# A change to a kernel

A Trainium2 kernel in raw Bass. Each change is traced through the code before it is run; then its result is given, and at the end why.

## The inputs

From the reference program:

~~~python
kernel_name = 'mk_perceiver_d2_seqx_r8_890e76'
~~~

The reference program's inputs, by name, type and shape:

~~~text
x: float32 [32, 64, 256]
ctx_512: float32 [32, 1601, 64]
L0_xattn_Wq: float32 [2048, 256]
L0_xattn_w_kc_q: float32 [16, 128, 192]
L0_xattn_w_kc_kv: float32 [16, 128, 64]
L0_xattn_W_qr: float32 [16, 192, 64]
L0_xattn_W_kr: float32 [16, 64, 64]
L0_xattn_Wo: float32 [256, 2048]
L0_attn_w_qkv: float32 [768, 256]
L0_attn_b_qkv: float32 [768]
L0_attn_w_out: float32 [256, 256]
L0_attn_b_out: float32 [256]
L0_ffn_Wr: float32 [16, 256]
L0_ffn_br: float32 [16]
L0_ffn_W1: float32 [1024, 256]
L0_ffn_W2: float32 [256, 1024]
L1_xattn_Wq: float32 [256, 256]
L1_xattn_Wkv_expand: float32 [512, 64]
L1_xattn_Wout: float32 [256, 256]
L1_attn_Wq: float32 [256, 2048]
L1_attn_bq: float32 [2048]
L1_attn_Wk: float32 [256, 128]
L1_attn_bk: float32 [128]
L1_attn_Wv: float32 [256, 128]
L1_attn_bv: float32 [128]
L1_attn_Wo: float32 [2048, 256]
L1_attn_bo: float32 [256]
L1_ffn_Wr: float32 [256, 8]
L1_ffn_We: float32 [8, 256, 256]
L1_ffn_be: float32 [8, 256]
~~~

## The kernel

This version passes the check below. Parts that the changes do not touch are left out, as marked.

~~~python
from contextlib import ExitStack
import concourse.bass as bass
from concourse import mybir
ALU = mybir.AluOpType
ACT = mybir.ActivationFunctionType
AX = mybir.AxisListType
F32 = mybir.dt.float32
F16 = mybir.dt.float16
I32 = mybir.dt.int32
P = 128
B, S, D = 32, 64, 256
L, DC = 1601, 64
H = 16
TOK = B * S
NT = TOK // P
KT = -(-L // P)
KEYS = KT * P
FULL_P = L // KT
QC = H * S
HH = H // 2
UNITS = 2 * KT
CH = 416
NCH = KEYS // CH
QT = QC // P
MAXES = QT * NCH
MR = 3
RING = 7
GT = 4
NG = NT // GT
GTOK = GT * P
EPS = 1e-5
FIRST_U = (6, 7)
LAST_U = 22
TURN_U = (2, 3)
SUMS_U, SPREAD_U, OUT_U = 8, 11, 15
SLOTS = [[(u, place) for u in range(FIRST_U[j], LAST_U + 1) for place in range(2) if place == 0 or u % 2 == 1] for j in range(2)]
def chunks_in(j, u, place):
    return [n for n in range(MAXES) if SLOTS[j][n * len(SLOTS[j]) // MAXES] == (u, place)]
class Steps:
    def __init__(self, engine, sem, base=0):
        self.engine, self.sem, self.base, self.n = engine, sem, base, 0
    def then(self, instruction, passed=None):
        instruction.then_inc(self.sem, 1)
        self.n += 1
        self.engine.wait_ge(self.sem, self.base + self.n)
        if passed:
            self.engine.sem_inc(passed, 1)
LN_STEPS = 14
def layernorm_rows(dve, steps, x_tiles, out_tiles, stats, mv, half_var, root, work, passed=None):
    n = len(x_tiles)
    for t in range(n - 1):
# ... lines 52 to 68 left out
def part_one(nc, a, x_res, ident, own, own_in):
    with ExitStack() as ctx:
        def sb(name, shape, dt=F32):
            return ctx.enter_context(nc.sbuf_tensor(name, shape, dt))
        def sem(name):
            return ctx.enter_context(nc.semaphore(name))
# ... lines 75 to 81 left out
        q_shift = [sb(f"q_shift{j}", [P, H, S], F16) for j in range(2)]
# ... lines 83 to 87 left out
        def load(sp, b, j):
            src = a["ctx"][bass.ds(b, 1), :, :].rearrange("a l d -> (a l) d")
            sp.dma_start(raw[j][0:FULL_P, :, :], src[0:FULL_P * KT, :].rearrange("(p t) d -> p t d", t=KT)).then_inc(keys_in[j], 16)
            sp.dma_start(raw[j][FULL_P:P, :, :], src[L - (P - FULL_P) * KT:L, :].rearrange("(p t) d -> p t d", t=KT)).then_inc(keys_in[j], 16)
        def load_ahead(sp):
            sp.dma_start(cos[:, :, :], a["cos"]).then_inc(consts_in, 16)
            sp.dma_start(sin[:, :, :], a["sin"]).then_inc(consts_in, 16)
            sp.dma_start(ident16[:, :], a["ident16"]).then_inc(consts_in, 16)
            sp.dma_start(pick[:, :, :], a["pick"]).then_inc(consts_in, 16)
            sp.dma_start(unpick[:, :, :], a["unpick"]).then_inc(consts_in, 16)
            for j in range(2):
                sp.dma_start(k_low[j][DC:P, :], a["k_rows"]).then_inc(consts_in, 16)
                sp.dma_start(q_shift[j][DC:P, :, :], a["q_rows"]).then_inc(consts_in, 16)
            for b in range(2):
                load(sp, b, b)
# ... lines 103 to 115 left out
        held = sb("held", [P, 512])
        inv = sb("inv", [P, P])
        mixed = sb("mixed", [P, HH, 2, S])
        s_bank = [ctx.enter_context(nc.psum_tensor(f"s_bank{k}", [P, 512], F32)) for k in range(2)]
        m_bank = [ctx.enter_context(nc.psum_tensor(f"m_bank{k}", [P, 512], F32)) for k in range(MR)]
        v_bank = ctx.enter_context(nc.psum_tensor("v_bank", [P, 512], F32))
        w_bank = [ctx.enter_context(nc.psum_tensor(f"w_bank{k}", [P, 512], F32)) for k in range(2)]
# ... lines 123 to 125 left out
        query_ready = sem("query_ready")
        query_high = sem("query_high")
        query_low = sem("query_low")
        stacked = sem("stacked")
        turned_ready = sem("turned_ready")
        key_high = sem("key_high")
        key_low = sem("key_low")
        chunk_ready = sem("chunk_ready")
        chunk_max = sem("chunk_max")
        max_steps = sem("max_steps")
        shift_known = sem("shift_known")
        shift_ready = sem("shift_ready")
        shift_placed = sem("shift_placed")
        score_ready = sem("score_ready")
        exp_done = sem("exp_done")
        value_done = sem("value_done")
        held_done = sem("held_done")
        sum_added = sem("sum_added")
        sum_ready = sem("sum_ready")
        inverted = sem("inverted")
        spread_ready = sem("spread_ready")
        doubled = sem("doubled")
        kv_filled = sem("kv_filled")
        norm_done = sem("norm_done")
        out_ready = sem("out_ready")
        x_added = sem("x_added")
        block = ctx.enter_context(nc.Block())
        def walk(engine, first, step):
            first()
            step(0, True, False)
            with engine.Fori(1, NT - 1) as i:
                step(i, False, False)
            step(NT - 1, False, True)
        @block.sync
        def _(sp):
            def step(i, is_first, is_last):
                for j in range(2):
                    if not is_last:
                        sp.wait_ge(rope_done, 2 * i + j + 1)
                        load(sp, 2 * i + j + 2, j)
            load_own(sp, a, own, own_in)
            walk(sp, lambda: None, step)
            sp.wait_ge(own_in, 16 * len(OWN))
        @block.gpsimd
        def _(pool):
            def step(i, is_first, is_last):
                for j in range(2):
                    b = 2 * i + j
                    for k in range(1, KT):
                        pool.wait_ge(exp_done, UNITS * b + 2 * k + 2)
                        if k == 1:
                            if not is_first:
                                pool.wait_ge(sum_ready, b - 1)
                            before = probs[0]
                        else:
                            pool.wait_ge(sum_added, (KT - 1) * b + k - 1)
                            before = sums[j]
                        pool.tensor_tensor(sums[j][:, :, :], before[:, :, :], probs[k % RING][:, :, :], ALU.add).then_inc(sum_added, 1)
            walk(pool, lambda: None, step)
        @block.scalar
        def _(act):
            def query_copy(tile):
                for piece in range(2):
                    act.wait_ge(query_ready, 2 * tile + piece + 1)
                    if not (isinstance(tile, int) and tile == 0):
                        act.wait_ge(stacked, 2 * tile)
                    act.activation(q_hi[:, 4 * piece:4 * piece + 4, :].rearrange("p a t -> p (a t)"), w_bank[piece][:, :], ACT.Copy).then_inc(query_high, 1)
            def key_copy(b, j, n):
                w = min(4 * P, KEYS - 512 * n)
                act.wait_ge(turned_ready, 4 * b + n + 1)
                act.activation(k_high[j][:, 512 * n:512 * n + w], w_bank[n % 2][:, 0:w], ACT.Copy).then_inc(key_high, 1)
            def double(b, j):
                act.wait_ge(rope_done, b + 1)
                act.activation(kv_pair[:, :, 1, :], kv_pair[:, :, 0, :], ACT.Copy).then_inc(doubled, 1)
            def fill_kv(b, j, first_use=False):
                if not first_use:
                    act.wait_ge(value_done, KT * (b - 1))
                act.activation(kv[j][:, :, :], kv_pair[:, :, 0, :], ACT.Copy).then_inc(kv_filled, 1)
            def shift_copy(b, j):
                for c in range(2):
                    act.wait_ge(shift_ready, 2 * b + c + 1)
                    act.activation(q_shift[j][DC:DC + 2, 8 * c:8 * c + 8, :].rearrange("p h s -> p (h s)"), w_bank[c][0:2, :], ACT.Copy).then_inc(shift_placed, 1)
            def first():
                act.wait_ge(consts_in, 16 * 9)
                query_copy(0)
                double(0, 0)
                fill_kv(0, 0, first_use=True)
                for n in range(4):
                    key_copy(0, 0, n)
                shift_copy(0, 0)
            def step(i, is_first, is_last):
                for j in range(2):
                    b = 2 * i + j
                    ahead = not (is_last and j == 1)
                    if ahead:
                        double(b + 1, 1 - j)
                    for u in range(UNITS):
                        k, half = divmod(u, 2)
                        act.wait_ge(score_ready, UNITS * b + u + 1)
                        if half == 0 and not (is_first and j == 0 and k < RING):
                            last = k - RING
                            batch = b
                            if last < 0:
                                last = max(t for t in range(k, KT, RING))
                                batch = b - 1
                            act.wait_ge(value_done, KT * batch + last + 1)
                            act.wait_ge(sum_added, (KT - 1) * batch + max(last, 1))
                        act.activation(probs[k % RING][:, half, :], s_bank[u % 2][:, :], ACT.Exp).then_inc(exp_done, 1)
                        if ahead:
                            if j == 1 and u == 1:
                                query_copy(i + 1)
                            if u == 1:
                                fill_kv(b + 1, 1 - j, first_use=is_first and j == 0)
                            if u == 24:
                                shift_copy(b + 1, 1 - j)
                            if 0 <= u - TURN_U[j] < 4:
                                key_copy(b + 1, 1 - j, u - TURN_U[j])
                    act.wait_ge(value_done, KT * (b + 1))
                    if not (is_first and j == 0):
                        act.wait_ge(norm_done, b)
                    act.activation(held[:, :], v_bank[:, :], ACT.Copy).then_inc(held_done, 1)
            walk(act, first, step)
        @block.vector
        def _(dve):
            def rope(b, j):
                dve.wait_ge(keys_in[j], 32 * ((b - j) // 2 + 1) if isinstance(b, int) else 16 * (b - j) + 32)
                if not (isinstance(b, int) and b == 0):
                    dve.wait_ge(turned_ready, 4 * b)
                    dve.wait_ge(kv_filled, b)
                dve.tensor_tensor(kv_pair[:, :, 0, :], raw[j][:, :, :], cos[:, :, :], ALU.mult).then_inc(rope_products, 1)
                dve.tensor_tensor(turned[:, :, 0:32], raw[j][:, :, 32:64], sin[:, :, 0:32], ALU.mult).then_inc(rope_products, 1)
                dve.tensor_tensor(turned[:, :, 32:64], raw[j][:, :, 0:32], sin[:, :, 32:64], ALU.mult).then_inc(rope_products, 1)
                dve.wait_ge(rope_products, 3 * b + 3)
                dve.tensor_tensor(kv_pair[:, :, 0, :], kv_pair[:, :, 0, :], turned[:, :, :], ALU.add).then_inc(rope_done, 1)
            def query_lows(tile):
                for piece in range(2):
                    dve.wait_ge(query_high, 2 * tile + piece + 1)
                    hi = q_hi[:, 4 * piece:4 * piece + 4, :].rearrange("p a t -> p (a t)")
                    lo = q_lo[:, 4 * piece:4 * piece + 4, :].rearrange("p a t -> p (a t)")
                    dve.tensor_tensor(lo, w_bank[piece][:, :], hi, ALU.subtract).then_inc(query_low, 1)
            def stack(b, j):
                if not (isinstance(b, int) and b < 2):
                    dve.wait_ge(score_ready, UNITS * (b - 1))
                dve.wait_ge(query_low, 2 * (b // 2) + 2 if isinstance(b, int) else b - j + 2)
                for e in range(2):
                    src = slice(DC * e, DC * e + DC)
                    dve.tensor_copy(q_both[j][0:DC, e::2, :], q_hi[src, :, S * j:S * j + S])
                    dve.tensor_copy(q_shift[j][0:DC, e::2, :], q_hi[src, :, S * j:S * j + S])
                    last = dve.tensor_copy(q_both[j][DC:P, e::2, :], q_lo[src, :, S * j:S * j + S])
                last.then_inc(stacked, 1)
            def key_lows(b, j):
                for n in range(4):
                    w = min(4 * P, KEYS - 512 * n)
                    dve.wait_ge(key_high, 4 * b + n + 1)
                    dve.tensor_tensor(k_low[j][0:DC, 512 * n:512 * n + w], w_bank[n % 2][0:DC, 0:w], k_high[j][0:DC, 512 * n:512 * n + w], ALU.subtract).then_inc(key_low, 1)
            def chunk(b, n):
                dve.wait_ge(chunk_ready, MAXES * b + n + 1)
                dve.tensor_reduce(maxes[:, n // NCH, n % NCH:n % NCH + 1], m_bank[n % MR][:, 0:CH], AX.X, ALU.max).then_inc(chunk_max, 1)
            def shift(b):
                dve.wait_ge(chunk_max, MAXES * (b + 1))
                dve.tensor_reduce(neg_max[:, :], maxes[:, :, :], AX.X, ALU.max, negate=True).then_inc(max_steps, 1)
                dve.wait_ge(max_steps, 2 * b + 1)
                dve.tensor_copy(neg_max2[:, :, 0], neg_max[:, :]).then_inc(max_steps, 1)
                dve.wait_ge(max_steps, 2 * b + 2)
                dve.tensor_tensor(neg_max2[:, :, 1], neg_max[:, :], neg_max2[:, :, 0], ALU.subtract).then_inc(shift_known, 1)
            def invert(b):
                dve.wait_ge(sum_ready, b + 1)
                dve.reciprocal(inv[0:QT, :], w_bank[0][0:QT, 0:P]).then_inc(inverted, 1)
            def normalise(b, j, tile):
                dve.wait_ge(spread_ready, b + 1)
                dve.wait_ge(held_done, b + 1)
                if j == 0 and not (isinstance(b, int) and b == 0):
                    dve.wait_ge(out_ready, tile)
                dve.tensor_tensor(mixed[:, :, j, :], held[:, :].rearrange("p (h s) -> p h s", h=HH),
                                  w_bank[1][:, :].rearrange("p (h s) -> p h s", h=HH), ALU.mult).then_inc(norm_done, 1)
            def add_out(tile):
                dve.wait_ge(out_ready, tile + 1)
                xt = x_res[:, bass.ds(tile, 1), :].rearrange("p a d -> p (a d)")
                dve.tensor_tensor(xt, w_bank[0][:, 0:D], xt, ALU.add).then_inc(x_added, 1)
            def first():
                dve.memset(inv[:, :], 0.0).then_inc(const_made, 1)
                dve.wait_ge(consts_in, 16 * 9)
                rope(0, 0)
                query_lows(0)
                stack(0, 0)
                key_lows(0, 0)
                for n in range(MAXES):
                    chunk(0, n)
                shift(0)
                rope(1, 1)
            def step(i, is_first, is_last):
                for j in range(2):
                    b = 2 * i + j
                    ahead = not (is_last and j == 1)
                    behind = not (is_first and j == 0)
                    if ahead:
                        if j == 1:
                            query_lows(i + 1)
                        stack(b + 1, 1 - j)
                        key_lows(b + 1, 1 - j)
                    for u in range(UNITS):
                        if ahead:
                            for n in chunks_in(j, u, 0) + chunks_in(j, u, 1):
                                chunk(b + 1, n)
                        if behind and u == SUMS_U:
                            invert(b - 1)
                        if behind and u == SPREAD_U:
                            normalise(b - 1, 1 - j, i)
                        if u == OUT_U and j == 0 and not is_first:
                            add_out(i - 1)
                    if ahead:
                        shift(b + 1)
                    if not is_last:
                        rope(b + 2, j)
            walk(dve, first, step)
            invert(B - 1)
            normalise(B - 1, 1, NT - 1)
            add_out(NT - 1)
        @block.tensor
        def _(pe):
            def queries(tile, after):
                for piece in range(2):
                    after(piece)
                    for pair in range(4):
                        for c in range(2):
                            h = 8 * piece + 2 * pair
                            last = pe.matmul(w_bank[piece][:, P * pair:P * pair + P],
                                             to_query[:, c, h:h + 2, :].rearrange("p h d -> p (h d)"),
                                             y_cols[:, c, bass.ds(tile * P, P)], start=(c == 0), stop=(c == 1))
                    last.then_inc(query_ready, 1)
            def turn_keys(b, j, n):
                for t in range(4 * n, min(4 * n + 4, KT)):
                    last = pe.transpose(w_bank[n % 2][:, P * (t % 4):P * (t % 4) + P],
                                        kv_pair[:, t, :, :].rearrange("p a d -> p (a d)"), ident[:, :])
                last.then_inc(turned_ready, 1)
            def chunk(b, j, n, first_batch=False):
                if n >= MR:
                    pe.wait_ge(chunk_max, MAXES * b + n - MR + 1)
                elif not first_batch:
                    pe.wait_ge(chunk_max, MAXES * b)
                g, c = divmod(n, NCH)
                pe.matmul(m_bank[n % MR][:, 0:CH], q_both[j][:, 2 * g:2 * g + 2, :].rearrange("p h s -> p (h s)"),
                          k_high[j][:, CH * c:CH * c + CH], start=True, stop=True).then_inc(chunk_ready, 1)
            def shift_rows(b, j):
                pe.wait_ge(shift_known, b + 1)
                for c in range(2):
                    for g in range(4 * c, 4 * c + 4):
                        last = pe.matmul(w_bank[c][0:2, P * (g % 4):P * (g % 4) + P], neg_max2[:, g, :], ident16[:, :], start=True, stop=True)
                    last.then_inc(shift_ready, 1)
            def score(b, j, u):
                t, half = divmod(u, 2)
                keys = slice(P * t, P * t + P)
                cols = slice(8 * half, 8 * half + 8)
                pe.matmul(s_bank[u % 2][:, :], k_high[j][:, keys], q_both[j][:, cols, :].rearrange("p h s -> p (h s)"), start=True, stop=False)
                pe.matmul(s_bank[u % 2][:, :], k_low[j][:, keys], q_shift[j][:, cols, :].rearrange("p h s -> p (h s)"), start=False, stop=True).then_inc(score_ready, 1)
            def values(b, j, t):
                for half in range(2):
                    last = pe.matmul(v_bank[DC * half:DC * half + DC, :], kv[j][:, t, :], probs[t % RING][:, half, :],
                                     start=(t == 0), stop=(t == KT - 1))
                last.then_inc(value_done, 1)
            def add_keys(b, j):
                pe.wait_ge(sum_added, (KT - 1) * (b + 1))
                for g in range(QT):
                    last = pe.matmul(w_bank[0][0:QT, 0:P], pick[:, g, :], sums[j][:, g // 4, P * (g % 4):P * (g % 4) + P], start=(g == 0), stop=(g == QT - 1))
                last.then_inc(sum_ready, 1)
            def spread_inverse(b):
                pe.wait_ge(inverted, b + 1)
                for g in range(QT // 2):
                    last = pe.matmul(w_bank[1][:, P * g:P * g + P], unpick[:, g, :], inv[:, :], start=True, stop=True)
                last.then_inc(spread_ready, 1)
            def project(tile):
                pe.wait_ge(norm_done, 2 * tile + 2)
                for h in range(HH):
                    last = pe.matmul(w_bank[0][:, 0:D], mixed[:, h, :, :].rearrange("p j s -> p (j s)"), to_out[:, h, :], start=(h == 0), stop=(h == HH - 1))
                last.then_inc(out_ready, 1)
            def first():
                pe.wait_ge(consts_in, 16 * 9)
                queries(0, lambda piece: None)
                pe.wait_ge(doubled, 1)
                for n in range(4):
                    if n < 2:
                        pe.wait_ge(query_low, n + 1)
                    else:
                        pe.wait_ge(key_low, n - 1)
                    turn_keys(0, 0, n)
                pe.wait_ge(key_high, 4)
                pe.wait_ge(stacked, 1)
                for n in range(MAXES):
                    chunk(0, 0, n, first_batch=True)
                pe.wait_ge(key_low, 4)
                shift_rows(0, 0)
                pe.wait_ge(const_made, 1)
            def step(i, is_first, is_last):
                for j in range(2):
                    b = 2 * i + j
                    nb = b + 1
                    ahead = not (is_last and j == 1)
                    behind = not (is_first and j == 0)
                    pe.wait_ge(shift_placed, 2 * b + 2)
                    for u in range(UNITS):
                        if not (is_first and j == 0 and u < 2):
                            pe.wait_ge(exp_done, UNITS * b + u - 1)
                        score(b, j, u)
                        if ahead and j == 1 and u == 0:
                            queries(i + 1, lambda piece: None)
                        if ahead and 0 <= u - TURN_U[j] < 4:
                            n = u - TURN_U[j]
                            if n == 0:
                                pe.wait_ge(doubled, nb + 1)
                            if n < 2:
                                if j == 1:
                                    pe.wait_ge(query_low, 2 * (i + 1) + n + 1)
                            else:
                                pe.wait_ge(key_low, 4 * nb + n - 1)
                            turn_keys(nb, 1 - j, n)
                        if ahead:
                            for n in chunks_in(j, u, 0):
# ... lines 443 to 448 left out
                        if u % 2 == 1 and t >= 1:
                            pe.wait_ge(exp_done, UNITS * b + 2 * t)
                            if t == 1:
                                if behind:
                                    pe.wait_ge(held_done, b)
                                pe.wait_ge(kv_filled, b + 1)
                            values(b, j, t - 1)
# ... lines 456 to 458 left out
                            add_keys(b - 1, 1 - j)
                        if behind and u == SPREAD_U:
                            if ahead:
                                pe.wait_ge(key_low, 4 * nb + 4)
                            spread_inverse(b - 1)
                        if ahead:
                            for n in chunks_in(j, u, 1):
                                if n < NCH:
                                    pe.wait_ge(key_high, 4 * nb + (CH * (n + 1) - 1) // 512 + 1)
                                chunk(nb, 1 - j, n)
                        if u == OUT_U and j == 0 and not is_first:
                            project(i - 1)
                        if ahead and u == 24:
                            if j == 0 and not is_first:
                                pe.wait_ge(x_added, i)
                            elif behind:
                                pe.wait_ge(norm_done, b)
                            shift_rows(nb, 1 - j)
                    pe.wait_ge(exp_done, UNITS * (b + 1))
                    values(b, j, KT - 1)
            walk(pe, first, step)
            pe.wait_ge(norm_done, B - 1)
            add_keys(B - 1, 1)
            spread_inverse(B - 1)
            project(NT - 1)
def fold(nc, a, x_res, ident, to_query, to_out, y_cols, load_ahead):
    HG = 8
    with ExitStack() as ctx:
        def sb(name, shape, dt=F32):
            return ctx.enter_context(nc.sbuf_tensor(name, shape, dt))
        def sem(name):
            return ctx.enter_context(nc.semaphore(name))
        wq = sb("wq", [P, H, D])
        wkc = sb("wkc", [96, 2, H, P])
# ... lines 493 to 504 left out
        bank = [ctx.enter_context(nc.psum_tensor(f"fold_bank{k}", [P, 512], F32)) for k in range(8)]
# ... lines 506 to 522 left out
        FB = 4
        @block.sync
        def _(sp):
            def load_x(g):
                tiles = slice(GT * g, GT * g + GT)
                sp.dma_start(x_res[:, tiles, :], a["x"].rearrange("(t p) d -> p t d", p=P)[:, tiles, :]).then_inc(x_in[g], 16)
            sp.dma_start(wqr[:, :, :], a["wqr"]).then_inc(key_weights_in, 16)
            sp.dma_start(wkr[:, :, :], a["wkr"]).then_inc(key_weights_in, 16)
            sp.dma_start(ident[:, :], a["ident"]).then_inc(ident_in, 16)
            load_x(0)
            sp.dma_start(wkc[:, :, :, :], a["wkc"]).then_inc(wkc_in, 16)
            load_x(1)
            sp.dma_start(wq[:, :, :], a["wq"]).then_inc(wq_in, 16)
            load_x(2)
            load_x(3)
            sp.dma_start(wkv[:, :, :], a["wkv"]).then_inc(out_weights_in, 16)
            sp.dma_start(wo[:, :, :], a["wo"]).then_inc(out_weights_in, 16)
            load_ahead(sp)
        @block.tensor
        def _(pe):
            def turn_rows(g):
                pe.wait_ge(rows_ready, g + 1)
                for c in range(2):
                    if g >= 2:
                        pe.wait_ge(cols_copied, 2 * (g - 2) + c + 1)
                    out = bank[FB + (2 * g + c) % 4]
                    for t in range(GT):
                        last = pe.transpose(out[:, P * t:P * t + P], y[:, g, t, P * c:P * c + P], ident[:, :])
                    last.then_inc(cols_ready, 1)
            pe.wait_ge(key_weights_in, 32)
            n = 0
            def begin():
                if n >= FB:
                    pe.wait_ge(job_copied, n - FB + 1)
                return bank[n % FB]
            for c in range(2):
                for g in range(2):
                    out = begin()
                    for h in range(HG):
                        last = pe.matmul(out[0:96, DC * h:DC * h + DC], wqr[:, HG * g + h, 96 * c:96 * c + 96], wkr[:, HG * g + h, :], start=True, stop=True)
                    last.then_inc(job_ready, 1)
                    n += 1
            pe.wait_ge(wkc_in, 16)
            for g in range(2):
                out = begin()
                pe.wait_ge(job_copied, 4)
                for h in range(HG):
                    for c in range(2):
                        last = pe.matmul(out[:, DC * h:DC * h + DC], wkc[:, c, HG * g + h, :], qr_kr[:, c, HG * g + h, :], start=(c == 0), stop=(c == 1))
                last.then_inc(job_ready, 1)
                n += 1
            pe.wait_ge(ident_in, 16)
            turn_rows(0)
            pe.wait_ge(wq_in, 16)
            for c in range(2):
                for g in range(2):
                    out = begin()
                    pe.wait_ge(job_copied, 6)
                    for h in range(HG):
                        last = pe.matmul(out[:, DC * h:DC * h + DC], wq[:, HG * g + h, P * c:P * c + P], kc_kr[:, HG * g + h, :], start=True, stop=True)
                    last.then_inc(job_ready, 1)
                    n += 1
            turn_rows(1)
            turn_rows(2)
            turn_rows(3)
            pe.wait_ge(out_weights_in, 32)
            for g in range(HH // 2):
                out = begin()
                for h in range(2 * g, 2 * g + 2):
                    for half in range(2):
                        last = pe.matmul(out[DC * half:DC * half + DC, D * (h - 2 * g):D * (h - 2 * g) + D],
                                         wkv[:, HH * half + h, :], wo[:, HH * half + h, :], start=True, stop=True)
                last.then_inc(job_ready, 1)
                n += 1
        @block.scalar
        def _(act):
            def job(n):
                act.wait_ge(job_ready, n + 1)
                src = bank[n % FB][0:dests[n].shape[0], :]
                act.activation(dests[n], src.rearrange("p (h d) -> p h d", d=dests[n].shape[-1]), ACT.Copy).then_inc(job_copied, 1)
            def cols(g):
                for c in range(2):
                    act.wait_ge(cols_ready, 2 * g + c + 1)
                    act.activation(y_cols[:, c, GTOK * g:GTOK * g + GTOK], bank[FB + (2 * g + c) % 4][:, :], ACT.Copy).then_inc(cols_copied, 1)
            for n in range(6):
                job(n)
            cols(0)
            for n in range(6, 10):
                job(n)
            for g in range(1, NG):
                cols(g)
            for n in range(10, len(dests)):
                job(n)
        @block.vector
        def _(dve):
            for g in range(NG):
                dve.wait_ge(x_in[g], 16)
                steps = Steps(dve, ln_steps, LN_STEPS * g)
                last = layernorm_rows(dve, steps, [x_res[:, GT * g + t, :] for t in range(GT)], [y[:, g, t, :] for t in range(GT)],
                                      stats, mv, half_var, root, work)
                assert steps.n == LN_STEPS
                last.then_inc(rows_ready, 1)
PARTS = 5
NB0, TOP0 = 16, 4
NE, TOP1 = 8, 2
HF = 1024
HC = HF // P
HD = D // H
HPC = P // HD
PV = 2 * HD + 2
SM = GT * 2
RANK_STEPS = 5
ATT_STEPS = 4
GATE_STEPS = 6
FFN_BANKS = (2, 3, 4, 7)
XV_BANKS = (7, 2, 3, 4)
XR = 3
def rank_below(dve, steps, logits, n, tri, diff, order, rank, keep, top):
    shape = [P, GT, n, n]
    flat = [t.rearrange("p t i j -> p (t i j)") for t in (diff, order)]
    steps.then(dve.tensor_tensor(diff, logits.unsqueeze(2).broadcast_to(shape), logits.unsqueeze(3).broadcast_to(shape), ALU.subtract))
    steps.then(dve.scalar_tensor_tensor(out=order.rearrange("p t i j -> p t (i j)"), in0=diff.rearrange("p t i j -> p t (i j)"), scalar=0.0,
                                        in1=tri.unsqueeze(1).broadcast_to([P, GT, n * n]), op0=ALU.is_equal, op1=ALU.mult))
    steps.then(dve.scalar_tensor_tensor(out=flat[1], in0=flat[0], scalar=0.0, in1=flat[1], op0=ALU.is_gt, op1=ALU.add))
    steps.then(dve.tensor_reduce(rank, order, AX.X, ALU.add))
    steps.then(dve.tensor_scalar(keep, rank, top - 0.5, None, ALU.is_lt))
def part_two(nc, a, out_dram, x_res, ident, own):
    with ExitStack() as ctx:
        def sb(name, shape, dt=F32):
            return ctx.enter_context(nc.sbuf_tensor(name, shape, dt))
        def sem(name):
            return ctx.enter_context(nc.semaphore(name))
# ... lines 655 to 676 left out
        bank = [ctx.enter_context(nc.psum_tensor(f"bank{k}", [P, 512], F32)) for k in range(8)]
# ... lines 678 to 685 left out
        arrived = {name: sem(name) for name in loads}
        def wait_in(engine, name):
            engine.wait_ge(arrived[name], 16 * len(loads[name]))
        def load_weights(sp):
            for name, pairs in loads.items():
                for dst, source in pairs:
                    sp.dma_start(dst, a[source]).then_inc(arrived[name], 16)
        fold_values(nc, bank, own, att_vo, att_row, load_weights)
        y = [sb(f"y2_{r}", [P, GT, D]) for r in range(2)]
# ... lines 695 to 798 left out
        SCALE = [float(D) ** -0.5, 1.0 / P]
        def x_tile(g, t):
            return x_res[:, bass.ds(g * GT + t, 1), :].rearrange("p a d -> p (a d)")
        def x_tiles(g, t, n):
            return x_res[:, bass.ds(g * GT + t, n), :].rearrange("p a d -> p (a d)")
        @block.sync
        def _(sp):
            def load(g):
                sp.dma_start(ctx_first[:, :, :, :], a["ctx_first"][:, bass.ds(g * 2 * GT, 2 * GT), :, :]).then_inc(first_in, 16)
            def step(i, ahead):
                for r in range(2):
                    if ahead or r == 0:
                        sp.wait_ge(xv_ready, 4 * (2 * i + r) + 4)
                        load(2 * i + r + 1)
                for r in range(2):
                    g = 2 * i + r
                    sp.wait_ge(x_new, 2 * PARTS * i + 2 * PARTS - 1 + r)
                    sp.dma_start(out_dram[bass.ds(g * GTOK, GTOK), :].rearrange("(t p) d -> p t d", p=P), x_res[:, bass.ds(g * GT, GT), :]).then_inc(stored, 16)
            sp.dma_start(pair_v[:, :, :, :], a["pair_v"]).then_inc(pair_v_const, 16)
            load(0)
            with sp.Fori(0, NG // 2 - 1) as i:
                step(i, True)
            step(NG // 2 - 1, False)
            sp.wait_ge(stored, 16 * NG)
        @block.gpsimd
        def _(pool):
            with pool.Fori(0, NG // 2) as i:
                def add_row(s, r):
                    pool.wait_ge(rows_ready, 2 * PARTS * i + 6 * s + r + 1)
                    pool.sem_inc(pool_passed, 1)
                    rows = x_res[:, bass.ds((2 * i + r) * GT, GT), :]
                    pool.tensor_tensor(rows, rows, att_row[s][:, :].unsqueeze(1).broadcast_to([P, GT, D]), ALU.add).then_inc(bias_added, 1)
                def cross_attention(g):
                    wait_in(pool, "cross_in")
                    pool.wait_ge(xk1_copied, g + 1)
                    pool.tensor_tensor(wide_k[1][:, :, :, :], xk1[:, :].rearrange("p (b s) -> p b s", s=S).unsqueeze(2).broadcast_to([P, 2 * GT, HPC, S]),
                                       head_mask[:, :].unsqueeze(1).unsqueeze(3).broadcast_to([P, 2 * GT, HPC, S]), ALU.mult).then_inc(wide1_done, 1)
                    for n in range(SM):
                        pool.wait_ge(xs_max, SM * g + n + 1)
                        pool.tensor_tensor(xs[n % XR][:, :, :], xs[n % XR][:, :, :], xmax[:, n % XR, :].unsqueeze(2).broadcast_to([P, HPC, S]), ALU.subtract).then_inc(xs_shifted, 1)
                for r in range(2):
                    add_row(0, r)
                for r in range(2):
                    cross_attention(2 * i + r)
                for r in range(2):
                    add_row(1, r)
        @block.scalar
        def _(act):
            with act.Fori(0, NG // 2) as i:
                def cols(n):
                    for c in range(2):
                        act.wait_ge(cols_ready, 2 * n + c + 1)
                        act.activation(yt[:, c, :], bank[c][:, :], ACT.Copy).then_inc(cols_copied, 1)
                def attention(s, r):
                    n = 4 * i + 2 * s + r
# ... lines 854 to 861 left out
                    act.wait_ge(vals_ready, 2 * n + 1)
                    act.activation(vals[:, 0:2, :].rearrange("p t d -> p (t d)"), bank[6][:, :], ACT.Copy).then_inc(vals_copied, 1)
                    act.wait_ge(att_steps, ATT_STEPS * n + 3)
                    for t in range(GT):
                        last = act.activation(att_p[:, t, :], masked[:, t, :], ACT.Exp, bias=att_shift[:, t:t + 1], scale=SCALE[s], accum_out=att_sum[:, t:t + 1])
                    last.then_inc(att_exp, 1)
                    act.wait_ge(att_turned, n + 1)
                    act.activation(att_pt[:, :], bank[1][:, :], ACT.Copy).then_inc(att_turned_copied, 1)
                def feed_forward(r):
                    g = 2 * i + r
                    cols(2 * PARTS * i + 2 + r)
                    for c in range(HC):
                        act.wait_ge(hidden_ready, HC * g + c + 1)
                        act.activation(hidden[:, c, :], bank[3 + c % 2][:, :], ACT.Gelu).then_inc(gelu_done, 1)
                        if c == HC - 2:
                            act.wait_ge(keep_turned, g + 1)
                            act.activation(keep_t[:, :], bank[7][0:NB0, :], ACT.Copy).then_inc(keep_copied, 1)
                def cross_attention(r):
                    g = 2 * i + r
                    if r == 0:
                        wait_in(act, "cross_in")
                    act.wait_ge(xk_ready, 2 * g + 2)
                    act.activation(xk1[:, :], bank[6][:, :], ACT.Copy).then_inc(xk1_copied, 1)
                    for h in range(HPC):
                        last = act.activation(wide_k[0][:, :, h, :], bank[5][:, :].rearrange("p (b s) -> p b s", s=S), ACT.Copy, scale=head_mask[:, h:h + 1])
                    last.then_inc(wide0_done, 1)
                    cols(2 * PARTS * i + 4 + r)
                    for c in range(2):
                        act.wait_ge(xq_ready, 2 * g + c + 1)
                        act.activation(xq[:, c, :], bank[c][:, :], ACT.Copy).then_inc(xq_copied, 1)
                    for n in range(SM + 2):
                        if n >= 2:
                            act.wait_ge(xpt_ready, SM * g + n - 1)
                            act.activation(xpt[n % 2][:, :, :].rearrange("p a q -> p (a q)"), bank[4 + n % 2][:, :], ACT.Copy).then_inc(xpt_copied, 1)
                        if n < SM:
                            act.wait_ge(xs_shifted, SM * g + n + 1)
                            act.activation(xp[n % 2][:, :], xs[n % XR][:, :, :].rearrange("p h s -> p (h s)"), ACT.Exp, scale=float(HD) ** -0.5).then_inc(xp_done, 1)
                    act.wait_ge(xot_ready, 2 * g + 1)
                    act.activation(xot[:, 0, :], bank[0][:, :], ACT.Copy).then_inc(xot_by_act, 1)
                def mix_experts(r):
                    g = 2 * i + r
                    cols(2 * PARTS * i + 8 + r)
                    act.wait_ge(gate_shifted, g + 1)
                    act.activation(gate[:, :, :], gate[:, :, :], ACT.Exp).then_inc(gate_exp, 1)
                    act.wait_ge(gate_turned, g + 1)
                    act.activation(gate_t[:, :], bank[7][0:NE, :], ACT.Copy).then_inc(gate_copied, 1)
                for r in range(2):
                    attention(0, r)
# ... lines 910 to 921 left out
                def normalised(part, r):
                    n = 2 * PARTS * i + 2 * part + r
                    g = 2 * i + r
                    if part > 0:
                        dve.wait_ge(x_new, n - 1)
                    dve.sem_inc(dve_passed, 1)
                    last = layernorm_rows(dve, Steps(dve, ln_steps, LN_STEPS * n), [x_tile(g, t) for t in range(GT)], [y[r][:, t, :] for t in range(GT)],
                                          stats, mv, half_var, root, work, passed=dve_passed)
                    last.then_inc(rows_ready, 1)
                def normalise_other(part, r):
                    if r == 0:
                        normalised(part, 1)
                    elif part + 1 < PARTS:
                        normalised(part + 1, 0)
# ... lines 936 to 989 left out
                    def finish(t):
                        dve.wait_ge(xo_ready, 2 * GT * g + 2 * t + 2)
                        pv = bank[6 + t % 2][:, 0:HPC * PV].rearrange("p (a v) -> p a v", v=PV)
                        dve.reciprocal(xinv[:, t, :].rearrange("p (a e) -> p a e", e=2), pv[:, :, 2 * HD:PV]).then_inc(xinv_done, 1)
                        dve.wait_ge(xinv_done, GT * g + t + 1)
                        for e in range(2):
                            last = dve.tensor_tensor(xo[:, t, :].rearrange("p (a e d) -> p a e d", e=2, d=HD)[:, :, e, :], pv[:, :, HD * e:HD * e + HD],
                                                     xinv[:, t, e::2].unsqueeze(2).broadcast_to([P, HPC, HD]), ALU.mult)
                        last.then_inc(xo_done, 1)
# ... lines 999 to 1066 left out
        def _(pe):
            with pe.Fori(0, NG // 2) as i:
                def tile(t):
                    return slice(P * t, P * t + P)
                def cols(part, r):
                    n = 2 * PARTS * i + 2 * part + r
                    pe.wait_ge(rows_ready, n + 1)
                    for c in range(2):
                        for t in range(GT):
                            last = pe.transpose(bank[c][:, tile(t)], y[r][:, t, P * c:P * c + P], ident[:, :])
                        last.then_inc(cols_ready, 1)
                    pe.wait_ge(cols_copied, 2 * n + 2)
                    if part + r > 0:
                        pe.wait_ge(x_new, n)
                def attention(s, r):
# ... lines 1082 to 1086 left out
                    for c in range(lins):
                        for k in range(2):
                            last = pe.matmul(bank[2 + c][:, :], att_w[s][:, k, c, :], yt[:, k, :], start=(k == 0), stop=(k == 1))
                        last.then_inc(lin_ready, 1)
                    def values(tiles):
                        for t in tiles:
                            for k in range(2):
                                last = pe.matmul(bank[6 + t // 2][:, D * (t % 2):D * (t % 2) + D], yt[:, k, tile(t)], att_vo[s][:, k, :], start=(k == 0), stop=(k == 1))
                        last.then_inc(vals_ready, 1)
                    values((0, 1))
                    pe.wait_ge(lin_copied, 12 * i + (8 + 2 * r if s else 4 * r) + lins)
                    parts = lins // 2
                    for t in range(GT):
# ... lines 1100 to 1123 left out
                    def hidden_chunk(c):
                        if c >= 2:
                            pe.wait_ge(gelu_done, HC * g + c - 1)
                        for k in range(2):
                            last = pe.matmul(bank[3 + c % 2][:, :], w1[:, k, P * c:P * c + P], yt[:, k, :], start=(k == 0), stop=(k == 1))
                        last.then_inc(hidden_ready, 1)
                    def hidden_out(c):
                        pe.wait_ge(hidden_masked, HC * g + c + 1)
                        for t, k in enumerate(FFN_BANKS):
                            last = pe.matmul(bank[k][:, 0:D], hidden[:, c, tile(t)], w2[:, c, :], start=(c == 0), stop=(c == HC - 1))
                        if c == HC - 1:
                            last.then_inc(ffn_ready, 1)
                    def spread_blocks(c):
                        pe.matmul(bank[5 + c % 2][:, :], spread[:, c, :], keep_t[:, :], start=True, stop=True).then_inc(spread_ready, 1)
# ... lines 1138 to 1251 left out
OWN = {"wv0": [P, 2, D],
# ... lines 1253 to 1256 left out
def load_own(sp, a, own, own_in):
    for name in OWN:
        sp.dma_start(own[name][tuple(slice(None) for _ in OWN[name])], a[name]).then_inc(own_in, 16)
def fold_values(nc, bank, own, att_vo, att_row, load_weights):
    with ExitStack() as ctx:
        def sb(name, shape, dt=F32):
            return ctx.enter_context(nc.sbuf_tensor(name, shape, dt))
        def sem(name):
            return ctx.enter_context(nc.semaphore(name))
# ... lines 1266 to 1273 left out
        def _(sp):
            load_weights(sp)
        @block.tensor
        def _(pe):
            for c in range(2):
                for k in range(2):
                    last = pe.matmul(bank[0][:, D * c:D * c + D], wv0[:, k, P * c:P * c + P], wo0[:, k, :], start=(k == 0), stop=(k == 1))
            last.then_inc(joined, 1)
            for k in range(2):
                last = pe.matmul(bank[1][:, 0:D], bv0[:, k, :], wo0[:, k, :], start=(k == 0), stop=(k == 1))
            last.then_inc(joined, 1)
            pe.wait_ge(heads_summed, 1)
            for c in range(2):
                last = pe.matmul(bank[2][:, D * c:D * c + D], wv1[:, P * c:P * c + P], wo1_sum[:, :], start=True, stop=True)
            last.then_inc(joined, 1)
            pe.matmul(bank[3][:, 0:D], bv1[:, :], wo1_sum[:, :], start=True, stop=True).then_inc(joined, 1)
        @block.scalar
        def _(act):
            for s in range(2):
                act.wait_ge(joined, 2 * s + 1)
                act.activation(att_vo[s][:, :, :].rearrange("p k d -> p (k d)"), bank[2 * s][:, :], ACT.Copy).then_inc(joined_copied, 1)
        @block.vector
        def _(dve):
            dve.tensor_reduce(wo1_sum[:, :], wo1[:, :, :].rearrange("p h d -> p d h"), AX.X, ALU.add).then_inc(heads_summed, 1)
            for s, bo in enumerate((bo0, bo1)):
                dve.wait_ge(joined, 2 * s + 2)
                dve.tensor_tensor(att_row[s][:, :], bank[2 * s + 1][:, 0:D], bo[:, :], ALU.add).then_inc(rows_made, 1)
def bass_perceiver_two_layers(nc, a, out):
    with ExitStack() as ctx:
        x_res = ctx.enter_context(nc.sbuf_tensor("x_res", [P, NT, D], F32))
        ident = ctx.enter_context(nc.sbuf_tensor("ident", [P, P], F32))
        own = {name: ctx.enter_context(nc.sbuf_tensor(name, shape, F32)) for name, shape in OWN.items()}
        own_in = ctx.enter_context(nc.semaphore("own_in"))
        part_one(nc, a, x_res, ident, own, own_in)
        part_two(nc, a, out, x_res, ident, own)
# ... lines 1309 to 1370 left out
def kernel(**inputs):
# ... lines 1372 to 1377 left out
    for name, v in _layouts({k: _np.asarray(v) for k, v in inputs.items()}).items():
        arrays[f"in_{name}"] = v
        args[name] = nc.dram_tensor(f"in_{name}", v.shape, _mybir.dt.from_np(v.dtype), kind="ExternalInput").ap()
    out = nc.dram_tensor("out", (TOK, D), _mybir.dt.float32, kind="ExternalOutput").ap()
# ... lines 1382 to 1385 left out
~~~

## The check

Each version is built for the chip and then run in the instruction-level simulator with its race detector on. The run must end, and the outputs must be finite and agree with the reference within bounds. A version can fail by a data race, a semaphore race, a deadlock, NaN or inf, wrong values, a read of memory that it has not written, or a refusal by the build. The simulator fills memory that was never written with NaN and refuses most reads of bytes that still belong to an earlier tile.

## Change 1, to the kernel above

~~~diff
--- before.py
+++ after.py
@@ -33,6 +33,9 @@
 LAST_U = 22
 TURN_U = (2, 3)
 SUMS_U, SPREAD_U, OUT_U = 8, 11, 15
+SHIFT_U = 23
+SHIFT_BY_DVE = 1
+HOLD_U = 0
 SLOTS = [[(u, place) for u in range(FIRST_U[j], LAST_U + 1) for place in range(2) if place == 0 or u % 2 == 1] for j in range(2)]
 def chunks_in(j, u, place):
     return [n for n in range(MAXES) if SLOTS[j][n * len(SLOTS[j]) // MAXES] == (u, place)]
@@ -135,7 +138,7 @@
         max_steps = sem("max_steps")
         shift_known = sem("shift_known")
         shift_ready = sem("shift_ready")
-        shift_placed = sem("shift_placed")
+        shift_placed = [sem(f"shift_placed{c}") for c in range(2)]
         score_ready = sem("score_ready")
         exp_done = sem("exp_done")
         value_done = sem("value_done")
@@ -182,6 +185,11 @@
                             before = sums[j]
                         pool.tensor_tensor(sums[j][:, :, :], before[:, :, :], probs[k % RING][:, :, :], ALU.add).then_inc(sum_added, 1)
             walk(pool, lambda: None, step)
+        def shift_copy(engine, b, j, c):
+            engine.wait_ge(shift_ready, 2 * b + c + 1)
+            dst, src = q_shift[j][DC:DC + 2, 8 * c:8 * c + 8, :].rearrange("p h s -> p (h s)"), w_bank[c][0:2, :]
+            op = engine.activation(dst, src, ACT.Copy) if c < 2 - SHIFT_BY_DVE else engine.tensor_copy(dst, src)
+            op.then_inc(shift_placed[c], 1)
         @block.scalar
         def _(act):
             def query_copy(tile):
@@ -201,10 +209,11 @@
                 if not first_use:
                     act.wait_ge(value_done, KT * (b - 1))
                 act.activation(kv[j][:, :, :], kv_pair[:, :, 0, :], ACT.Copy).then_inc(kv_filled, 1)
-            def shift_copy(b, j):
-                for c in range(2):
-                    act.wait_ge(shift_ready, 2 * b + c + 1)
-                    act.activation(q_shift[j][DC:DC + 2, 8 * c:8 * c + 8, :].rearrange("p h s -> p (h s)"), w_bank[c][0:2, :], ACT.Copy).then_inc(shift_placed, 1)
+            def hold(b, first_use=False):
+                act.wait_ge(value_done, KT * (b + 1))
+                if not first_use:
+                    act.wait_ge(norm_done, b)
+                act.activation(held[:, :], v_bank[:, :], ACT.Copy).then_inc(held_done, 1)
             def first():
                 act.wait_ge(consts_in, 16 * 9)
                 query_copy(0)
@@ -212,7 +221,8 @@
                 fill_kv(0, 0, first_use=True)
                 for n in range(4):
                     key_copy(0, 0, n)
-                shift_copy(0, 0)
+                for c in range(2 - SHIFT_BY_DVE):
+                    shift_copy(act, 0, 0, c)
             def step(i, is_first, is_last):
                 for j in range(2):
                     b = 2 * i + j
@@ -231,20 +241,20 @@
                             act.wait_ge(value_done, KT * batch + last + 1)
                             act.wait_ge(sum_added, (KT - 1) * batch + max(last, 1))
                         act.activation(probs[k % RING][:, half, :], s_bank[u % 2][:, :], ACT.Exp).then_inc(exp_done, 1)
+                        if u == HOLD_U and not (is_first and j == 0):
+                            hold(b - 1, first_use=is_first and j == 1)
                         if ahead:
                             if j == 1 and u == 1:
                                 query_copy(i + 1)
                             if u == 1:
                                 fill_kv(b + 1, 1 - j, first_use=is_first and j == 0)
-                            if u == 24:
-                                shift_copy(b + 1, 1 - j)
+                            if u == SHIFT_U:
+                                for c in range(2 - SHIFT_BY_DVE):
+                                    shift_copy(act, b + 1, 1 - j, c)
                             if 0 <= u - TURN_U[j] < 4:
                                 key_copy(b + 1, 1 - j, u - TURN_U[j])
-                    act.wait_ge(value_done, KT * (b + 1))
-                    if not (is_first and j == 0):
-                        act.wait_ge(norm_done, b)
-                    act.activation(held[:, :], v_bank[:, :], ACT.Copy).then_inc(held_done, 1)
             walk(act, first, step)
+            hold(B - 1)
         @block.vector
         def _(dve):
             def rope(b, j):
@@ -312,6 +322,8 @@
                 for n in range(MAXES):
                     chunk(0, n)
                 shift(0)
+                for c in range(2 - SHIFT_BY_DVE, 2):
+                    shift_copy(dve, 0, 0, c)
                 rope(1, 1)
             def step(i, is_first, is_last):
                 for j in range(2):
@@ -335,6 +347,8 @@
                             add_out(i - 1)
                     if ahead:
                         shift(b + 1)
+                        for c in range(2 - SHIFT_BY_DVE, 2):
+                            shift_copy(dve, b + 1, 1 - j, c)
                     if not is_last:
                         rope(b + 2, j)
             walk(dve, first, step)
@@ -421,13 +435,17 @@
                     nb = b + 1
                     ahead = not (is_last and j == 1)
                     behind = not (is_first and j == 0)
-                    pe.wait_ge(shift_placed, 2 * b + 2)
                     for u in range(UNITS):
+                        if u < 2:
+                            pe.wait_ge(shift_placed[u], b + 1)
                         if not (is_first and j == 0 and u < 2):
                             pe.wait_ge(exp_done, UNITS * b + u - 1)
                         score(b, j, u)
+                        if u == 0 and behind:
+                            pe.wait_ge(exp_done, UNITS * b)
+                            values(b - 1, 1 - j, KT - 1)
                         if ahead and j == 1 and u == 0:
-                            queries(i + 1, lambda piece: None)
+                            queries(i + 1, lambda piece: pe.wait_ge(shift_placed[piece], b + 1))
                         if ahead and 0 <= u - TURN_U[j] < 4:
                             n = u - TURN_U[j]
                             if n == 0:
@@ -468,15 +486,15 @@
                                 chunk(nb, 1 - j, n)
                         if u == OUT_U and j == 0 and not is_first:
                             project(i - 1)
-                        if ahead and u == 24:
+                        if ahead and u == SHIFT_U:
                             if j == 0 and not is_first:
                                 pe.wait_ge(x_added, i)
                             elif behind:
                                 pe.wait_ge(norm_done, b)
                             shift_rows(nb, 1 - j)
-                    pe.wait_ge(exp_done, UNITS * (b + 1))
-                    values(b, j, KT - 1)
             walk(pe, first, step)
+            pe.wait_ge(exp_done, UNITS * B)
+            values(B - 1, 1, KT - 1)
             pe.wait_ge(norm_done, B - 1)
             add_keys(B - 1, 1)
             spread_inverse(B - 1)
~~~

### Trace

1. The hunks, in order.
 - New constants: `SHIFT_U = 23`, `SHIFT_BY_DVE = 1`, `HOLD_U = 0`.
 - `shift_placed` becomes two semaphores, one per half c.
 - `shift_copy(engine, b, j, c)` moves to outer scope: c=0 on scalar, c=1 on vector. It reads `w_bank[c][0:2]` and writes `q_shift[j][64:66]`, heads 8c to 8c+7.
 - `hold` takes over the `v_bank` to `held` copy. It runs after exp 0 of the next batch, and once after the walk.
 - Scalar's in-step copy drops from u 24 to 23 and does c=0 only. Its end-of-batch block goes.
 - Vector gains the c=1 copy after each `shift`.
 - Tensor waits on `shift_placed[u]` at u 0 and 1. The last `values` moves behind score 0 of the next batch, `queries` gets a per-piece wait, `shift_rows` moves to u 23, and the final `values` follows the walk.

2. Numbers: KT=13, UNITS=26, MAXES=32, RING=7, KEYS=1664=4*416, QT=8. `values` for t=12 reads `probs[5]`, and `shift_placed[c]` rises once per batch.

3. Operand legality of the vector copy. `dve.tensor_copy(dst, src)` reads one PSUM input, `w_bank[1][0:2,:]`, F32, 512 columns. It writes F16 in SBUF at partitions 64-65. The Trainium skill's PSUM page lets VectorE read PSUM at element alignment, and its 4-byte dtype limit concerns writes into PSUM only. Heads 8 to 15 of one row are 512 contiguous elements. The differing start partitions match in kind the existing `q_both[j][DC:DC + DC...]`-style move in `stack`, which takes `q_lo` at 0 to partition 64. Values are F16 shift parts passed through an identity product and so survive the cast. Legal.

4. Does each score see its own half? Score u=0 uses heads 0:8, placed by c=0, after `pe.wait_ge(shift_placed[0], b + 1)`. Score u=1 uses heads 8:16 after `shift_placed[1]`. For b=0 the copies in `first` give 1 and 1; for b=31, step 30 gives 32 and 32. Later units have passed both waits. Each semaphore has one incrementing engine (scalar for 0, vector for 1), so different increments cannot meet the same count. Closed.

5. May vector overwrite `q_shift[1-j][64:66]` while older scores read it? For batch b+1 the last readers are scores of b-1. `stack(b + 1, ...)` earlier on vector waits `score_ready >= 26*b`, which is all of them. Batches 0 and 1 have no earlier reader, and their initial `q_rows` loads are covered by `consts_in` at 144 in vector's `first`. Closed. On scalar, `score_ready` has been waited to 26*b+24 by then.

6. Bank reuse after the shift copies. Reads of `w_bank[0]` (scalar) and `w_bank[1]` (vector) wait `shift_ready` 2b+1 and 2b+2, so the tensor engine has finished each bank. The next writer before an odd batch other than the last is `queries` at u=0: piece 0 after `shift_placed[0]`, piece 1 through the lambda after `shift_placed[1] >= b+1`; in batch 31, which has no `queries`, the next writers are `add_keys` at u=8 and `spread_inverse` at u=11, after both waits. Without that lambda piece 1 would collide, since `shift_placed[1]` is otherwise awaited only at u=1. Before an even batch the next writers are `turn_keys` n=0 at u=2 and n=1 at u=3, after both waits. Closed by those lines.

7. `shift_rows` at u 23. LAST_U is 22, so all 32 chunks are issued by then, and `shift_known` needs only vector's loop to finish. For j=0 past the first step, `x_added >= i` covers project's output in bank 0; vector's `normalise(b-1)`, which read bank 1, precedes that add in its FIFO. For j=1, `norm_done >= b` covers the spread, and the `invert` read precedes the spread through `inverted`. For step 0, j=0, vector's `key_lows` reads precede the `shift_known` increment in its FIFO. Closed.

8. The delayed `values`. In batch b the tensor engine does score 0, waits `exp_done >= 26*b`, then issues t=12 of b-1. Is `probs[5]` still intact? Scalar rewrites it at k=5, where last=-2 becomes 12 and the wait is `value_done >= 13*(b-1)+13`. Slot 0 at k=0 needs only t=7, so score 0 and exp 0 do not wait for the delayed product. `kv[1-j]` is refilled at u=1 after `value_done >= 13*b`, which includes it. In `v_bank` it still accumulates before t=0 of batch b at u=3, in tensor order. Closed.

9. `hold(b-1)` waits `value_done >= 13*b`, met by step 8, and `norm_done >= b-1`, meaning `normalise(b-2)`, done in step b-1 at u 11. At b=1 first_use skips that wait and `held` is fresh. Tensor's t=0 at u=3 waits `held_done >= b`, exactly the number of holds 0 to b-1, so the `v_bank` read ends before the overwrite. `normalise(b-1)` at u 11 also waits `held_done >= b`. Closed.

10. Cycle search. At the start of batch b scalar runs `double(b+1)`, needing `rope_done >= b+2`; vector's rope follows its c=1 copy, which needs `shift_rows` from u 23 of the preceding batch. That needs `shift_known`, raised just before the copy, and chunk traffic already issued. Scalar at u 23 waits `shift_ready` after exp 23; the tensor engine before it needs exps through 22 only. Tensor's `queries` at u=0 come after the delayed values and need exp 26*b, whose score was already issued in batch b-1. In `first`, vector waits `shift_ready >= 2`; after the chunks tensor waits `key_low >= 4` and `shift_known >= 1`, both earlier on vector. No cycle.

11. Tail. Tensor waits `exp_done >= 832`, issues t=12 of batch 31 and raises `value_done` to 416. Scalar's `hold(31)` waits 416 and `norm_done >= 31`, from `normalise(30)` in step 31. Vector's `normalise(31)` waits `held_done >= 32`: 31 in-step holds plus this one. Closed. A few lines of tensor's `step` around `add_keys` are left out; their surroundings are not moved.

12. The riskiest new access is the vector read of `w_bank[1]` against `queries` piece 1, closed by the lambda's `pe.wait_ge(shift_placed[piece], b + 1)`. Next is the late `probs[5]` read, closed by `value_done` at k=5. No printed line leaves a fault, so the forecast is a pass.

Verdict before the run: it passes the check (chance of passing: 92 in 100).

### Result

The version passed the check.

## Why change 1 passed

A near version failed with a data race:

~~~text
PsumBankConflict: PSUM bank conflict (core 0): PE WRITE(w_bank1) and the earlier DVE READ(w_bank1) both use PSUM bank 7, partitions 0-31, and nothing orders them: the earlier instruction is DVE instruction #205 and engine PE is only synchronized with DVE instructions through #204.
Prior Instruction I-1884 : DVE TensorCopy wait:S[shift_ready]>=4 out=[dt.float16@q_shift1_set+66048:[[1024, 2], [1, 512]]] in=[dt.float32@w_bank1_set:[[512, 2], [1, 512]]]  update:S[shift_placed1]++1
[cut]
~~~

From that version to this one (the hunks that bear on the fault; 5 others are left out):

~~~diff
--- before.py
+++ after.py
@@ -437,6 +442,9 @@
                             pe.wait_ge(exp_done, UNITS * b + u - 1)
                         score(b, j, u)
+                        if u == 0 and behind:
+                            pe.wait_ge(exp_done, UNITS * b)
+                            values(b - 1, 1 - j, KT - 1)
                         if ahead and j == 1 and u == 0:
-                            queries(i + 1, lambda piece: None)
+                            queries(i + 1, lambda piece: pe.wait_ge(shift_placed[piece], b + 1))
                         if ahead and 0 <= u - TURN_U[j] < 4:
                             n = u - TURN_U[j]
~~~

The easiest place to break is `w_bank[1]`. Splitting `shift_placed` moves the wait for half 1 to u=1, but in an odd batch other than the last `queries(i + 1, ...)` writes both banks at u=0. What keeps this right is `lambda piece: pe.wait_ge(shift_placed[piece], b + 1)`: piece 1 waits for the c=1 copy before its first matmul.

The near version has `lambda piece: None` there. Its message names the DVE TensorCopy with `S[shift_ready]>=4`. Since 2b+c+1=4 gives b=1, c=1, this is the copy from `w_bank[1]` into `q_shift[1]`. The write is likely piece 1 of `queries(1, ...)`, because at that point the tensor engine has waited only on `shift_placed[0]`. That matches "only synchronized with DVE instructions through #204", the vector instruction just before this copy; the lines that would show which one it is are not printed.

With `SHIFT_BY_DVE = 1` the c=1 copy stays on vector, so the lambda, not that constant, closes the gap. The kernel before the change was protected by `pe.wait_ge(shift_placed, 2 * b + 2)` ahead of the u loop.

The deciding rule is in the message, and the Trainium skill's PSUM page agrees: different engines must be kept apart per bank and quadrant, or the hardware raises an error. The near version on a chip: not run.

The trace in hindsight. The forecast was right. Step 6 decided it, naming the exact collision and the lambda that prevents it.

Some side statements are false. Step 4: "step 30 gives 32"; steps run 0 to 15, and the increment comes in batch 30 (i=15, j=0). Step 10: "needs exps through 22 only"; the waits at u=23 are for 26b+22, which covers exps 0 to 21. Steps 9 and 11 make the same slip as step 4: "step b-1" and "step 31" are batches, and batch 31 is i=15, j=1. None of these alters a conclusion.

Step 3's "F16 shift parts" rests on the unprinted declaration of `neg_max2`, and steps 8 and 11 lean on partly omitted lines of `step`. The pass settles, for the simulator, the open doubts about the delayed `values`, the moved `hold` and the search for cycles.

To carry over. When one semaphore that guarded two PSUM banks is split into one per bank and its waits move later, check every writer of each bank issued between the old wait and the new one, here `queries` at u=0.
